# A change to a kernel

A Trainium2 kernel in raw Bass. Each change is traced through the code before it is run; then its result is given, and at the end why.

## The inputs

From the reference program:

~~~python
kernel_name = 'mk_early_fusion_d1_tok_img256_r4_7dc271'
~~~

The reference program's inputs, by name, type and shape:

~~~text
x: float32 [32, 64, 64, 3]
txt: float32 [32, 77, 64]
L0_tok_fc0_w: float32 [3, 64]
L0_tok_fc0_b: float32 [64]
L0_tok_w1r: float32 [4, 64, 64, 16, 16]
L0_tok_w1i: float32 [4, 64, 64, 16, 16]
L0_tok_w2r: float32 [4, 64, 64, 16, 16]
L0_tok_w2i: float32 [4, 64, 64, 16, 16]
L0_tok_pw_w: float32 [4, 64, 64]
L0_tok_pw_b: float32 [4, 64]
L0_tok_gamma: float32 [4, 64]
L0_tok_beta: float32 [4, 64]
L0_tok_fc1_w: float32 [64, 128]
L0_tok_fc1_b: float32 [128]
L0_tok_fc2_w: float32 [128, 1]
L0_tok_fc2_b: float32 [1]
L0_attn_Wqkv: float32 [64, 1536]
L0_attn_bqkv: float32 [1536]
L0_attn_W0: float32 [512, 64]
L0_attn_b0: float32 [64]
L0_ffn_gate_w: float32 [64, 16]
L0_ffn_gate_b: float32 [16]
L0_ffn_w1: float32 [16, 64, 128]
L0_ffn_w2: float32 [16, 64, 128]
L0_ffn_w3: float32 [16, 128, 64]
~~~

## The kernel

This version passes the check below. Parts that the changes do not touch are left out, as marked.

~~~python
import numpy as np
import concourse.bass as bass
from concourse import mybir
from contextlib import ExitStack
IMG, SIDE, CH, WIDTH, LAYERS = 32, 64, 3, 64, 4
M1, M2 = 16, 16
PAIRS = IMG // 2
PX = SIDE * SIDE
KY, KX = 2 * M1, M2
MODES = KY * KX
CHUNKS = 8
CM = MODES // CHUNKS
WP = MODES // 16
HIDDEN1 = 128
TXT, D = 77, 64
SEQ = SIDE + TXT
TOK = IMG * SEQ
EPS = 1e-5
def dft_constants():
# ... lines 20 to 38 left out
    parts = [ident, f1.reshape(128, 64), none, f2.reshape(128, 64), none, i1, avg, i2.reshape(128, 256)]
    return np.concatenate(parts, axis=1).astype(np.float32)
NCONST = 128 + 128 + 128 + 256 + 128 + 256
def build_fno(nc, small, x6, fc0, fc0T, fc0b, wmix, pwT, pwb, gamma, beta, consts, z_d, X_d, G_d, layers=LAYERS):
# ... lines 43 to 45 left out
    with ctx:
        def sb(name, shape, dt=f32):
            return ctx.enter_context(nc.sbuf_tensor(name, shape, dt))
        def sem(name):
            return ctx.enter_context(nc.semaphore(name))
# ... lines 51 to 60 left out
        P = [ctx.enter_context(nc.psum_tensor(f"P{i}", [128, 512], f32)) for i in range(8)]
# ... lines 62 to 85 left out
        rstd, std = small[:, 14:15], small[:, 15:16]
        fc0b4k = small[:, 24:25]
        tmp = small[:, 26:28]
        eps_c, minus = small[:, 28:29], small[:, 29:30]
        S = {n: sem(n) for n in (
# ... lines 91 to 97 left out
        zl = [[sem(f"zl{u}{q}") for q in range(4)] for u in range(2)]
        xl = [sem(f"xl{u}") for u in range(4)]
        gl = [sem(f"gl{u}") for u in range(2)]
        xst = [sem(f"xst{u}") for u in range(2)]
        x0st = [sem(f"x0st{u}") for u in range(4)]
        gst = [sem(f"gst{u}") for u in range(2)]
        yst = [sem(f"yst{u}") for u in range(2)]
# ... lines 105 to 134 left out
        def over_steps(eng, body, last=PAIRS // 2 + 1):
# ... lines 136 to 156 left out
        def _(sp):
# ... lines 158 to 177 left out
            def layer_parameters(l):
                for h in range(2):
                    o = slice(h * 64, h * 64 + 64)
                    sp.dma_start(wbd[o, o], pwT[l]).then_inc(S["s_parload"], 16)
                    for dst, src in ((pwb_c, pwb), (gam_c, gamma), (bet_c, beta)):
                        sp.dma_start(dst[o, :], src[l]).then_inc(S["s_parload"], 16)
# ... lines 184 to 204 left out
            def inv_loads(l, first):
# ... lines 206 to 208 left out
                def step(t, u, q):
                    a = At(t, u, q, 0)
                    inner = not isinstance(a.pair, int)
                    if q == 0 and a.ok:
                        if inner:
                            sp.wait_ge(S["pI1"], l * 64 + a.pair * 4 - 4)
                        for v in range(2):
                            for h in range(2):
                                dst = Gt[u][v * 64:v * 64 + 64, :].rearrange("p (k h o) -> p h k o", h=2, o=WIDTH)[:, h]
                                sp.dma_start(dst, G_s[h, a.t, u, :, :, v]).then_inc(gl[u], 16)
# ... lines 219 to 261 left out
        def _(pool):
# ... lines 263 to 270 left out
            for b in range(PAIRS):
# ... lines 272 to 275 left out
                nc.gpsimd.tensor_tensor(plane(X, 0), plane(X, 2), minus.rearrange("p (a b) -> p a b", a=1).broadcast_to([128, CHUNKS, CM]), ALU.mult).then_inc(S["a0_neg"], 1)
# ... lines 277 to 279 left out
            def inv(l, rows):
                enter(pool, "pool", 3 * l + 2)
                def step(t, u, q):
                    a = At(t, u, q, 4)
                    if a.ok:
                        pool.wait_ge(S["z_hi"], l * 64 + a.s + 1)
                        nc.gpsimd.tensor_tensor(zparts[0:rows, a.q % 2, 1, :], zbuf[a.par][0:rows, a.q * 1024:a.q * 1024 + 1024],
                                                zparts[0:rows, a.q % 2, 0, :], ALU.subtract).then_inc(S["z_split"], 1)
# ... lines 288 to 296 left out
        def _(pe):
            nc.tensor.nop().then_inc(S["pF2"], 1)
            pe.wait_ge(S["s_const"], 32)
            pe.wait_ge(S["x0_load"], 16)
            def tr(out, in_):
# ... lines 302 to 353 left out
            def inv(l, first):
# ... lines 355 to 362 left out
                def step(t, u, q):
# ... lines 364 to 380 left out
                    if a.ok:
                        pe.wait_ge(S["z_split"], l * 64 + a.s + 1)
                        pe.wait_ge(S["eT3"], l * 64 + a.s + 1)
                        for h in range(2):
                            bank = P[4 + 2 * (a.q % 2) + h]
# ... lines 386 to 390 left out
                            for i in range(2):
                                half = bank[:, i * 256:i * 256 + 256]
# ... lines 393 to 401 left out
            def fwd(l):
                enter(pe, "pe", 3 * l)
                def step(t, u, q):
                    a = At(t, u, q, 2)
                    if a.ok:
                        wait(pe, "z_gelu", (l - 1) * 64 + a.s + 1)
                        for h in range(2):
                            wait(pe, "eT1", (l - 1) * 128 + a.s * 2 + h - 1)
                            for i in range(4):
                                o = a.q * 1024 + h * 512 + i * 128
                                last = tr(P[h][:, i * 128:i * 128 + 128], zbuf[a.par][:, o:o + 128])
# ... lines 413 to 424 left out
                    if a.ok:
                        wait(pe, "eF1", (l - 1) * 64 + a.pair * 4 + 4)
                        wait(pe, "eT2", (l - 1) * 64 + a.s)
                        for i in range(4):
                            last = tr(P[2][:, i * 128:i * 128 + 128], A1[a.par][:, (4 * a.q + i) * 128:(4 * a.q + i) * 128 + 128])
# ... lines 430 to 447 left out
        def _(act):
            act.wait_ge(S["s_w0"], 36 * 16)
            for b in range(PAIRS):
# ... lines 451 to 453 left out
                nc.scalar.activation(plane(Xs0[b % 4], 1), P[2 * (b % 2)][:, :].rearrange("p (k m) -> p k m", m=CM), ACT.Copy).then_inc(S["a0_re"], 1)
            leave(act, "act")
            def mix(l):
                enter(act, "act", 3 * l + 1)
                for k in range(KY):
# ... lines 459 to 462 left out
                    nc.scalar.activation(Gs[k % 2][0:64, 512:1024], P[n % 4][0:64, :], ACT.Copy).then_inc(S["eMa"], 1)
                leave(act, "act")
            def inv(l, first):
                enter(act, "act", 3 * l + 2)
                def step(t, u, q):
# ... lines 468 to 480 left out
                    if c.ok:
# ... lines 482 to 486 left out
                        nc.scalar.activation(zparts[0:rows, c.q % 2, 0, :], z, ACT.Copy).then_inc(S["z_hi"], 1)
# ... lines 488 to 498 left out
            def fwd(l):
                enter(act, "act", 3 * l)
                def step(t, u, q):
                    a = At(t, u, q, 0)
                    if a.ok:
                        wait(act, zl[a.par][a.q], z_loads_before(l, "A") + a.t * 16 + 16)
                        o = slice(a.q * 1024, a.q * 1024 + 1024)
                        nc.scalar.activation(zbuf[a.par][:, o], zbuf[a.par][:, o], ACT.Gelu, bias=bbi, scale=bsc).then_inc(S["z_gelu"], 1)
                    a = At(t, u, q, 3)
                    if a.ok:
                        act.wait_ge(S["pF1"], (l - 1) * 64 + a.s + 1)
                        nc.scalar.activation(A1[a.par].rearrange("p (k y) -> p y k", y=SIDE)[:, 16 * a.q:16 * a.q + 16],
                                             P[3 + a.q % 2][:, :].rearrange("p (y k) -> p y k", k=2 * KX), ACT.Copy).then_inc(S["eF1"], 1)
                    a = At(t, u, q, 8)
                    if a.ok and a.q % 2 == 1:
# ... lines 514 to 518 left out
                        nc.scalar.activation(plane_by_kx(Xs[a.par], 1, 8 * g, 8), F[:, 0], ACT.Copy)
                        nc.scalar.activation(plane_by_kx(Xs[a.par], 2, 8 * g, 8), F[:, 1], ACT.Copy)
                        nc.scalar.activation(plane_by_kx(Xs[a.par], 0, 8 * g, 8), F[:, 1], ACT.Copy, scale=-1.0).then_inc(S["eF2"], 1)
# ... lines 522 to 533 left out
        def _(dve):
            chained = [0]
            def link(ins):
                chained[0] += 1
                ins.then_inc(S["chain"], 1)
                dve.wait_ge(S["chain"], chained[0])
            dve.wait_ge(S["s_const"], 32)
            link(nc.vector.tensor_copy(i2h[:, :], i2r))
            link(nc.vector.tensor_tensor(i2l[:, :], i2r, i2h[:, :], ALU.subtract))
            nc.vector.nop().then_inc(S["eF2"], 2)
            for n, (kind, g, h) in enumerate(A0):
# ... lines 545 to 547 left out
                if kind == "T1":
                    dst = hT[g % 2][:, h * 512:h * 512 + 512].rearrange("p (i c) -> p i c", c=128)[:, :, 0:96]
                    src = P[h][:, :].rearrange("p (i c) -> p i c", c=128)[:, :, 0:96]
                elif kind == "F1":
                    dst = A1[0][0:96, :].rearrange("p (k y) -> p y k", y=SIDE)[:, 16 * g:16 * g + 16]
                    src = P[3 + g % 2][0:96, :].rearrange("p (y k) -> p y k", k=2 * KX)
                elif kind == "T2":
                    dst = hT2[g % 2][:, 0:512].rearrange("p (i c) -> p i c", c=128)[:, :, 0:96]
                    src = P[g % 2][:, :].rearrange("p (i c) -> p i c", c=128)[:, :, 0:96]
                else:
                    dst = Xx.rearrange("p (r y k) -> p k r y", r=2, k=KX)[:, 4 * g:4 * g + 4]
                    src = P[3 + g % 2][0:96, 0:256].rearrange("p (k r y) -> p k r y", k=4, r=2)
                nc.vector.tensor_copy(dst, src).then_inc(S["a0_ev"], 1)
            dve.wait_ge(S["s_w0"], 36 * 16)
            link(nc.vector.tensor_scalar(fc0b4k, fc0b_c, float(PX), None, ALU.mult))
            for b in range(PAIRS):
# ... lines 564 to 568 left out
                nc.vector.tensor_tensor(Xs0[b % 4][:, CM:CM + 1], Xs0[b % 4][:, CM:CM + 1], fc0b4k, ALU.add).then_inc(S["a0_dc"], 1)
# ... lines 570 to 578 left out
            def inv(l, first):
# ... lines 580 to 586 left out
                if first:
                    nc.vector.tensor_tensor(bias0, P[6][:, 0:1], pwb_c, ALU.add).then_inc(S["eStat"], 1)
# ... lines 589 to 591 left out
                nc.vector.tensor_tensor(pwl[0:rows, :], pw, pwh[0:rows, :], ALU.subtract).then_inc(S["pw_split"], 1)
                def step(t, u, q):
                    a = At(t, u, q, 5)
                    if a.ok:
# ... lines 596 to 600 left out
                        nc.vector.tensor_tensor(atl, P[2 + a.q % 2][:, :], ath, ALU.subtract).then_inc(S["eT3"], 1)
# ... lines 602 to 616 left out
                link(nc.vector.tensor_tensor(e2, mv[:, 0:1], mv[:, 0:1], ALU.mult))
                nc.vector.tensor_tensor(st2[:, 1:2], mv[:, 1:2], e2, ALU.add).then_inc(S["sAggr"], 1)
                dve.wait_ge(S["pStat"], l + 2)
                link(nc.vector.tensor_copy(tmp, P[0][:, 0:2]))
                link(nc.vector.tensor_tensor(e2, tmp[:, 0:1], tmp[:, 0:1], ALU.mult))
                nc.vector.tensor_tensor(e2, tmp[:, 1:2], e2, ALU.subtract).then_inc(S["sVar"], 1)
                dve.wait_ge(S["sRstd"], l + 1)
                link(nc.vector.reciprocal(rstd, std))
                link(nc.vector.tensor_tensor(bsc, rstd, gam_c, ALU.mult))
                link(nc.vector.tensor_tensor(e2, tmp[:, 0:1], bsc, ALU.mult))
                link(nc.vector.tensor_tensor(bbi, bet_c, e2, ALU.subtract))
# ... lines 628 to 652 left out
PER = TOK // ROWS
# ... lines 654 to 656 left out
NT = 376
EXPERTS, HID = 16, 128
def attention_constants():
# ... lines 660 to 662 left out
    order = np.tile(np.arange(EXPERTS, dtype=np.float64), (96, 1))
    ident = np.eye(128)[0:96]
    return np.concatenate([mask, spread, order, ident], axis=1).astype(np.float32)
NACONST = PER + 128 + EXPERTS + 128
# ... lines 667 to 681 left out
        self.par = (u - back) % 2
# ... lines 683 to 686 left out
def build_head(nc, bsc, bbi, z_d, H_d, txt, fc1, fc1b, fc2, fc2b):
# ... lines 688 to 690 left out
    with ctx:
        sb = lambda name, shape, dt=f32: ctx.enter_context(nc.sbuf_tensor(name, shape, dt))
        sem = lambda name: ctx.enter_context(nc.semaphore(name))
# ... lines 694 to 696 left out
        ghi, glo = sb("hgh", [128, 2, 4, 512], f32r), sb("hgl", [128, 2, 4, 512], f32r)
# ... lines 698 to 702 left out
        one = sb("h1", [128, 1])
        ob, ob2 = sb("hob", [32, 512]), sb("hob2", [32, 512])
        P = [ctx.enter_context(nc.psum_tensor(f"HP{i}", [128, 512], f32)) for i in range(8)]
        zeroed, params, text, parts, chain = sem("h_zeroed"), sem("h_params"), sem("h_text"), sem("h_parts"), sem("h_chain")
        z_in = [[sem(f"h_z{u}{q}") for q in range(4)] for u in range(2)]
        h_ready, z_hi, z_split, hid_done, g_ready, g_hi, g_split, out_done, ob_ready, stored = (
            sem("h_" + n) for n in ("ready", "zhi", "zsplit", "hid_done", "g_ready", "ghi", "gsplit", "out_done", "ob_ready", "stored"))
        half_sum = sem("h_half")
# ... lines 711 to 741 left out
        def _(pool):
            nc.gpsimd.memset(f1[:, :, :], 0.0)
            nc.gpsimd.memset(one[:, :], 1.0)
            nc.gpsimd.memset(fz[:, :], 0.0).then_inc(zeroed, 1)
            pool.wait_ge(zeroed, 1)
            def step(t, u, q):
                a = At(t, u, q, 0)
                if a.ok:
# ... lines 750 to 752 left out
                    nc.gpsimd.tensor_tensor(zhi[:, a.q % 2, :], z, one[:, :].broadcast_to([128, 1024]), ALU.mult).then_inc(z_hi, 1)
                    pool.wait_ge(z_hi, a.s + 1)
                    nc.gpsimd.tensor_tensor(zlo[:, a.q % 2, :], z, zhi[:, a.q % 2, :], ALU.subtract).then_inc(z_split, 1)
# ... lines 756 to 773 left out
        def _(pe):
            pe.wait_ge(parts, 1)
            def step(t, u, q):
                a = At(t, u, q, 1)
                if a.ok:
                    pe.wait_ge(z_split, a.s + 1)
                    for k in range(4):
                        h, o = k // 2, (k % 2) * 512
                        hi, lo = zhi[:, a.q % 2, o:o + 512], zlo[:, a.q % 2, o:o + 512]
                        wait(pe, g_ready, a.s * 4 + k - 3)
                        nc.tensor.matmul(P[k][:, :], f1hi[:, h, :], hi, start=True, stop=False)
                        nc.tensor.matmul(P[k][:, :], f1lo[:, h, :], hi, start=False, stop=False)
                        nc.tensor.matmul(P[k][:, :], f1hi[:, h, :], lo, start=False, stop=True).then_inc(hid_done, 1)
                a = At(t, u, q, 3)
                if a.ok:
                    if a.par == 0 and a.q == 0:
                        wait(pe, ob_ready, a.t)
                    for k in range(4):
                        j = (k // 2) * 16 + a.par * 8 + a.q * 2 + k % 2
                        pe.wait_ge(g_split, a.s * 4 + k + 1)
                        nc.tensor.matmul(P[4][0:64, :], fzr[:, 63 - j:127 - j], ghi[:, a.q % 2, k, :],
# ... lines 795 to 800 left out
        def _(dve):
            chained = [0]
            def link(ins):
                chained[0] += 1
                ins.then_inc(chain, 1)
                dve.wait_ge(chain, chained[0])
            dve.wait_ge(params, 80)
            link(nc.vector.tensor_copy(f1hi[:, :, :], f1[:, :, :]))
            link(nc.vector.tensor_tensor(f1lo[:, :, :], f1[:, :, :], f1hi[:, :, :], ALU.subtract))
            link(nc.vector.tensor_copy(fzr[:, :], fz[:, :]))
            nc.vector.tensor_tensor(fzr[:, 95:96], fz[:, 63:64], fzr[:, 63:64], ALU.subtract).then_inc(parts, 1)
            def step(t, u, q):
                a = At(t, u, q, 1)
                if a.ok:
                    for k in range(4):
# ... lines 816 to 818 left out
                        nc.vector.tensor_copy(ghi[:, a.q % 2, k, :], g[:, a.q % 2, k, :]).then_inc(g_hi, 1)
                        dve.wait_ge(g_hi, a.s * 4 + k + 1)
                        nc.vector.tensor_tensor(glo[:, a.q % 2, k, :], g[:, a.q % 2, k, :], ghi[:, a.q % 2, k, :], ALU.subtract).then_inc(g_split, 1)
                a = At(t, u, q, 3)
                if a.ok and a.par == 1 and a.q == 3:
                    dve.wait_ge(out_done, a.t * 8 + 8)
                    wait(dve, stored, a.t * 64)
                    nc.vector.tensor_scalar(ob2[:, :], P[4][32:64, :], bia[0:32, 1:2], None, ALU.add).then_inc(half_sum, 1)
                    dve.wait_ge(half_sum, a.t + 1)
                    nc.vector.tensor_tensor(ob[:, :], P[4][0:32, :], ob2[:, :], ALU.add).then_inc(ob_ready, 1)
            over_pairs_steps(dve, step)
def layernorm(nc, ALU, AX, link, dve, act_sqrt, H, xn, stat, n=PER):
    mean, var, rstd = stat[:, 0:n], stat[:, n:2 * n], stat[:, 2 * n:3 * n]
    Hv = H.rearrange("p (j d) -> p j d", d=D)
    first, second = xn[:, :, 0:D], xn[:, :, D:2 * D]
    def over_d(x):
        return x.rearrange("p (j o) -> p j o", o=1).broadcast_to([ROWS, n, D])
    link(nc.vector.tensor_reduce(mean, Hv, axis=AX.X, op=ALU.add))
    link(nc.vector.tensor_scalar(mean, mean, 1.0 / D, None, ALU.mult))
    link(nc.vector.tensor_tensor(first, Hv, over_d(mean), ALU.subtract))
    link(nc.vector.tensor_tensor(second, first, first, ALU.mult))
    link(nc.vector.tensor_reduce(var, second, axis=AX.X, op=ALU.add))
    act_sqrt(var, rstd)
    link(nc.vector.reciprocal(rstd, rstd))
    link(nc.vector.tensor_tensor(first, first, over_d(rstd), ALU.mult))
    return nc.vector.tensor_copy(second, first)
def build_attention(nc, H, H_d, wqkv, bqkv, w0, b0, aconst):
# ... lines 846 to 848 left out
    with ctx:
        sb = lambda name, shape, dt=f32: ctx.enter_context(nc.sbuf_tensor(name, shape, dt))
        sem = lambda name: ctx.enter_context(nc.semaphore(name))
        cst = sb("ac", [96, NACONST])
        mask, spread, ident = cst[:, 0:PER], cst[:, PER:PER + 128], cst[:, PER + 128 + EXPERTS:]
        xT = sb("axT", [128, TOK], f32r)
        whi, wlo = sb("awh", [128, 12, 128], f32r), sb("awl", [128, 12, 128], f32r)
        bias = sb("ab", [128, 24])
        VT = sb("aV", [128, HP, TOK])
        QT = sb("aQ", [128, TOK])
        KZ = sb("aKZ", [128, ROWS, 2, 48])
        KZv = KZ[:, :, :, :].rearrange("p (b s) h c -> p b s h c", s=3)
        w0s, b0s = sb("aw0", [128, HP, D]), sb("ab0", [D, 1])
# ... lines 862 to 864 left out
        wraw = QT[:, 0:12 * 128].rearrange("p (c m) -> p c m", c=12)
        xn = VT[0:96, 0:2, :].rearrange("p a n -> p (a n)")[:, 0:PER * 128].rearrange("p (j d) -> p j d", d=128)
        Dg = sb("aD", [96, ROWS, PER])
        oT = QT[0:D, :]
        TILES = [(b, min(b + 9, ROWS)) for b in range(0, ROWS, 9)]
        NTI = len(TILES)
        P = [ctx.enter_context(nc.psum_tensor(f"AP{i}", [128, 512], f32)) for i in range(8)]
        S = {n: sem("at_" + n) for n in ("h", "par", "chain", "var", "rstd", "xn", "tr", "xT", "zero", "qkv", "evA", "evD", "kz", "sc", "max", "exp", "diag", "norm", "sp", "av", "o", "oA", "ot", "done", "whi", "wready")}
# ... lines 873 to 882 left out
        def dests(hp, x, s, r):
            if x == 0:
                yield slice(0, 128), QT[:, :].rearrange("p (r s) -> p s r", s=3)[:, s, r * NT:r * NT + NT]
            elif x == 1:
                for h in range(2):
                    o = slice(h * 64, h * 64 + 64)
                    yield o, KZv[o, r * 8:r * 8 + 8, s, h, 0:PER]
            else:
                yield slice(0, 128), VT[:, hp, :].rearrange("p (b s i) -> p b s i", s=3, i=PER)[:, r * 8:r * 8 + 8, s]
        def tiled(tile, x):
            return tile if x == 0 else tile.rearrange("p (b i) -> p b i", i=PER)
        @block.sync
        def _(sp):
            sp.dma_start(H, H_d.rearrange("i n -> (i n)").rearrange("(p n) -> p n", p=ROWS)).then_inc(S["h"], 16)
            sp.dma_start(cst[:, :], aconst).then_inc(S["par"], 16)
            for h in range(2):
                sp.dma_start(wraw[h * 64:h * 64 + 64], wqkv).then_inc(S["par"], 16)
            sp.dma_start(bias[:, 0:12], bqkv).then_inc(S["par"], 16)
            sp.dma_start(w0s[:, :, :], w0).then_inc(S["par"], 16)
# ... lines 902 to 907 stand in the diff
                    pool.wait_ge(S["sp"], hp * NTI)
                for b in range(IMG):
                    pool.wait_ge(S["exp"], hp * ROWS + b * 3 + 3)
                    own = E[:, b % 2, :].rearrange("p (k n) -> p k n", k=3)[:, :, 0:3 * PER - 2:3]
                    nc.gpsimd.tensor_tensor(Dg[:, b * 3:b * 3 + 3, :], own, mask.rearrange("p (o c) -> p o c", o=1).broadcast_to([96, 3, PER]), ALU.mult).then_inc(S["diag"], 1)
        @block.tensor
        def _(pe):
            pe.wait_ge(S["par"], 96)
            pe.wait_ge(S["xn"], 1)
            for j in range(PER):
                if j >= 8 and j % 4 == 0:
                    pe.wait_ge(S["xT"], j // 4 - 1)
                last = nc.tensor.matmul(P[(j // 4) % 2][:, (j % 4) * 96:(j % 4) * 96 + 96], xn[:, j, :], ident[:, 0:96], start=True, stop=True, is_transpose=True)
# ... lines 921 to 927 stand in the diff
                    if n >= 6:
                        pe.wait_ge(S["evA" if n % 2 == 0 else "evD"], n // 2 - 2)
                    rows = xT[:, x * THIRD + r * NT:x * THIRD + r * NT + NT]
                    nc.tensor.matmul(P[n % 6][:, 0:NT], whi[:, s * HP + hp, :], rows, start=True, stop=False)
                    nc.tensor.matmul(P[n % 6][:, 0:NT], wlo[:, s * HP + hp, :], rows, start=False, stop=True).then_inc(S["qkv"], 1)
                    n += 1
                pe.wait_ge(S["evA"], hp * 18 + 18)
                pe.wait_ge(S["evD"], hp * 18 + 18)
                for b in range(IMG + 6):
                    m = hp * IMG + b
                    if b < IMG:
# ... lines 939 to 944 left out
                    if i is not None:
                        (lo, hi), m = TILES[i], hp * NTI + i
# ... lines 947 to 949 left out
                        nc.tensor.matmul(P[6 + m % 2][:, 0:(hi - lo) * PER], spread, Dg[:, lo:hi, :].rearrange("p b c -> p (b c)"), start=True, stop=True).then_inc(S["sp"], 1)
            for i, (lo, hi) in enumerate(TILES):
# ... lines 952 to 954 left out
                for hp in range(HP):
                    last = nc.tensor.matmul(P[i % 2][0:D, 0:(hi - lo) * PER], w0s[:, hp, :], VT[:, hp, lo * PER:hi * PER], start=hp == 0, stop=hp == HP - 1)
                last.then_inc(S["o"], 1)
            pe.wait_ge(S["oA"], NTI)
            for g in range(6):
                if g >= 2:
                    pe.wait_ge(S["done"], g - 1)
                js = range(g * 8, min(g * 8 + 8, PER))
                for j in js:
                    last = nc.tensor.matmul(P[2 + g % 2][0:96, (j - g * 8) * D:(j - g * 8) * D + D], oT[:, j:j + 1 + PER * 95:PER], ident[0:D, 0:D], start=True, stop=True, is_transpose=True)
                last.then_inc(S["ot"], 1)
        @block.scalar
# ... lines 967 to 973 stand in the diff
                    if n % 2 == 0:
                        act.wait_ge(S["qkv"], n + 1)
                        if n % 36 == 0:
                            act.wait_ge(S["zero"], 1)
                            if hp:
                                act.wait_ge(S["sc"], hp * IMG)
                        c = s * HP + hp + (12 if x == 0 else 0)
                        for rows, dst in dests(hp, x, s, r):
                            last = nc.scalar.activation(dst, tiled(P[n % 6][rows, 0:NT], x), ACT.Identity, bias=bias[rows, c:c + 1], scale=0.125 if x == 0 else 1.0)
                        last.then_inc(S["evA"], 1)
                    n += 1
# ... lines 985 to 992 left out
            for i, (lo, hi) in enumerate(TILES):
                act.wait_ge(S["o"], i + 1)
                dst = oT.rearrange("d (b i s) -> d b s i", i=PER, s=3)[:, lo // 3:hi // 3]
                nc.scalar.activation(dst, P[i % 2][0:D, 0:(hi - lo) * PER].rearrange("d (b s i) -> d b s i", s=3, i=PER), ACT.Identity, bias=b0s[:, :]).then_inc(S["oA"], 1)
        @block.vector
        def _(dve):
            chained = [0]
            def link(ins):
                chained[0] += 1
                ins.then_inc(S["chain"], 1)
                dve.wait_ge(S["chain"], chained[0])
            dve.wait_ge(S["h"], 16)
            link(nc.vector.memset(stat[:, 3 * PER:], EPS))
            def act_sqrt(var, rstd):
                link(nc.vector.tensor_copy(var, var)) if False else None
                nc.vector.nop().then_inc(S["var"], 1)
# ... lines 1009 to 1018 stand in the diff
                dve.wait_ge(S["tr"], g + 1)
                k = min(4, PER - 4 * g)
                src = P[g % 2][:, 0:k * 96].rearrange("d (j p) -> d j p", p=96)
                link(nc.vector.tensor_copy(xv[:, 4 * g:4 * g + k], src))
                nc.vector.tensor_tensor(xv[64:128, 4 * g:4 * g + k], src[64:128], xv[64:128, 4 * g:4 * g + k], ALU.subtract).then_inc(S["xT"], 1)
            n = 0
            for hp in range(HP):
                for x, s, r in groups(hp):
                    if n % 2 == 1:
                        dve.wait_ge(S["qkv"], n + 1)
# ... lines 1029 to 1033 left out
                        for rows, dst in dests(hp, x, s, r):
                            last = nc.vector.tensor_scalar(dst, tiled(P[n % 6][rows, 0:NT], x), bias[rows, c:c + 1], 0.125 if x == 0 else 1.0, ALU.add, ALU.mult)
                        last.then_inc(S["evD"], 1)
                    n += 1
                for b in range(IMG + 6):
# ... lines 1039 to 1043 left out
                    if i is not None:
                        lo, hi = TILES[i]
                        dve.wait_ge(S["exp"], hp * ROWS + hi)
                        link(nc.vector.reciprocal(sums[:, lo:hi], sums[:, lo:hi]))
                        dve.wait_ge(S["diag"], hp * IMG + hi // 3)
                        dd = Dg[:, lo:hi, :]
                        nc.vector.tensor_tensor(dd, dd, sums[:, lo:hi].rearrange("p (b o) -> p b o", o=1).broadcast_to([96, hi - lo, PER]), ALU.mult).then_inc(S["norm"], 1)
                    i = tile_at(b, 7)
                    if i is not None:
                        (lo, hi), m = TILES[i], hp * NTI + i
                        dve.wait_ge(S["evA"], (hp + 1) * 18)
                        dve.wait_ge(S["sp"], m + 1)
                        v = VT[:, hp, lo * PER:hi * PER]
                        nc.vector.tensor_tensor(v, P[6 + m % 2][:, 0:(hi - lo) * PER], v, ALU.mult).then_inc(S["av"], 1)
            for g in range(6):
                dve.wait_ge(S["ot"], g + 1)
                k = min(8, PER - g * 8)
                h = H[:, g * 512:g * 512 + k * D]
                nc.vector.tensor_tensor(h, P[2 + g % 2][0:96, 0:k * D], h, ALU.add).then_inc(S["done"], 1)
def build_moe(nc, H, out, dT_d, gate, gateb, w12, w3, aconst):
    f32, f32r = mybir.dt.float32, mybir.dt.float32r
    ALU, ACT, AX = mybir.AluOpType, mybir.ActivationFunctionType, mybir.AxisListType
    ctx = ExitStack()
    with ctx:
        sb = lambda name, shape, dt=f32: ctx.enter_context(nc.sbuf_tensor(name, shape, dt))
        sem = lambda name: ctx.enter_context(nc.semaphore(name))
        cst = sb("mc", [96, NACONST])
        order, ident = cst[:, PER + 128:PER + 128 + EXPERTS], cst[:, PER + 128 + EXPERTS:]
        xT = sb("mxT", [128, TOK], f32r)
# ... lines 1073 to 1078 stand in the diff
        dTs = sb("mdT", [EXPERTS, TOK])
# ... lines 1080 to 1098 stand in the diff
            for h in range(2):
                sp.dma_start(wraw[h * 64:h * 64 + 64], w12).then_inc(S["par"], 16)
                sp.dma_start(graw[h * 64:h * 64 + 64, :], gate).then_inc(S["par"], 16)
            sp.dma_start(w3s[:, :, :], w3).then_inc(S["par"], 16)
            sp.dma_start(gb[:, :], gateb.broadcast_to([96, EXPERTS])).then_inc(S["par"], 16)
            sp.wait_ge(S["dte"], 12)
            sp.dma_start(dT_d, dTs[:, :]).then_inc(S["dst"], 16)
            sp.wait_ge(S["dst"], 16)
            for n in range(12 * 4):
                t, c = n // 4, n % 4
                if n >= 2:
                    sp.wait_ge(S["hid"], (n - 2) * QE + QE)
                src = dT_d[c * QE:c * QE + QE, t * NT:t * NT + NT].rearrange("(o e) n -> o e n", o=1).broadcast_to([128, QE, NT])
                sp.dma_start(dB[:, n % 2], src).then_inc(dbs[n % 2], 16)
            for g in range(6):
                sp.wait_ge(S["fin"], g + 1)
                k = min(8, PER - g * 8)
                sp.dma_start(out.rearrange("i n -> (i n)").rearrange("(p n) -> p n", p=ROWS)[:, g * 512:g * 512 + k * D], H[:, g * 512:g * 512 + k * D]).then_inc(S["st"], 16)
# ... lines 1117 to 1128 stand in the diff
            pe.wait_ge(S["xn"], 1)
            for j in range(PER):
                if j >= 8 and j % 4 == 0:
                    pe.wait_ge(S["xT"], j // 4 - 1)
                last = nc.tensor.matmul(P[(j // 4) % 2][:, (j % 4) * 96:(j % 4) * 96 + 96], xn[:, j, :], ident[:, 0:96], start=True, stop=True, is_transpose=True)
                if j % 4 == 3 or j == PER - 1:
                    last.then_inc(S["tr"], 1)
            pe.wait_ge(S["xT"], 12)
            pe.wait_ge(S["w"], 1)
            for j in range(PER):
                last = nc.tensor.matmul(P[2 + j // 16][0:96, (j % 16) * 32:(j % 16) * 32 + 32], xT[:, j:j + 1 + PER * 95:PER], ghi[:, :], start=True, stop=True)
            last.then_inc(S["lg"], 1)
            pe.wait_ge(S["rt"], 1)
            for g in range(12):
                if g >= 2:
                    pe.wait_ge(S["dte"], g - 1)
                k = min(4, PER - 4 * g)
# ... lines 1146 to 1169 stand in the diff
                    pe.wait_ge(S["fin"], g - 1)
                for j in range(g * 8, min(g * 8 + 8, PER)):
                    last = nc.tensor.matmul(P[6 + g % 2][0:96, (j - g * 8) * D:(j - g * 8) * D + D], acc[:, j:j + 1 + PER * 95:PER], ident[0:D, 0:D], start=True, stop=True, is_transpose=True)
# ... lines 1173 to 1196 stand in the diff
            def link(ins):
                chained[0] += 1
                ins.then_inc(S["chain"], 1)
                dve.wait_ge(S["chain"], chained[0])
            link(nc.vector.memset(stat[:, 3 * PER:], EPS))
            def act_sqrt(var, rstd):
# ... lines 1203 to 1214 stand in the diff
                k = min(4, PER - 4 * g)
                src = P[g % 2][:, 0:k * 96].rearrange("d (j p) -> d j p", p=96)
# ... lines 1217 to 1229 stand in the diff
                src = P[2 + b][0:96, 0:k * 32].rearrange("p (j w e) -> p j w e", w=2, e=E_)
                link(nc.vector.tensor_copy(lg[:, 16 * b:16 * b + k], src[:, :, 1]))
                link(nc.vector.tensor_tensor(lg[:, 16 * b:16 * b + k], src[:, :, 0], lg[:, 16 * b:16 * b + k], ALU.add))
            link(nc.vector.tensor_tensor(lg, lg, over_j(gb[:, :]), ALU.add))
            link(nc.vector.tensor_reduce(cols[0], lg, axis=AX.X, op=ALU.max))
            nc.vector.tensor_tensor(lg, lg, over_e(cols[0]), ALU.subtract).then_inc(S["lgd"], 1)
            dve.wait_ge(S["lgd"], 2)
            link(nc.vector.tensor_reduce(cols[0], lg, axis=AX.X, op=ALU.add))
            link(nc.vector.reciprocal(cols[0], cols[0]))
            link(nc.vector.tensor_tensor(pr, lg, over_e(cols[0]), ALU.mult))
            link(nc.vector.tensor_copy(rest, pr))
# ... lines 1241 to 1252 stand in the diff
            link(nc.vector.tensor_tensor(pr, pr, one1, ALU.mult))
            nc.vector.tensor_tensor(disp[:, :, :], pr, over_e(cols[1]), ALU.mult).then_inc(S["rt"], 1)
            dv = dTs[:, :].rearrange("e (p j) -> e j p", j=PER)
            for g in range(12):
# ... lines 1257 to 1268 stand in the diff
                h = H[:, g * 512:g * 512 + k * D]
                nc.vector.tensor_tensor(h, P[6 + g % 2][0:96, 0:k * D], h, ALU.add).then_inc(S["fin"], 1)
def build(nc, a, out):
    f32 = mybir.dt.float32
    z_d = nc.dram_tensor("z_d", (PAIRS, 128, PX), f32).ap()
    X_d = nc.dram_tensor("X_d", (CHUNKS, WIDTH, IMG, 3 * CM), f32).ap()
    G_d = nc.dram_tensor("G_d", (IMG, 2, KY, KX * WIDTH), f32).ap()
    H_d = nc.dram_tensor("H_d", (IMG, SEQ * D), f32).ap()
    dT_d = nc.dram_tensor("dT_d", (EXPERTS, TOK), f32).ap()
    with ExitStack() as ctx:
        small = ctx.enter_context(nc.sbuf_tensor("small", [128, 64], f32))
        build_fno(nc, small, a["x6"], a["fc0"], a["fc0T"], a["fc0b"], a["wmix"], a["pwT"], a["pwb"], a["gamma"], a["beta"], a["consts"], z_d, X_d, G_d)
        build_head(nc, small[:, 12:13], small[:, 13:14], z_d, H_d, a["txt"], a["fc1"], a["fc1b"], a["fc2"], a["fc2b"])
        H = ctx.enter_context(nc.sbuf_tensor("H", [ROWS, PER * D], f32))
        build_attention(nc, H[:, :], H_d, a["wqkv"], a["bqkv"], a["w0"], a["b0"], a["aconst"])
        build_moe(nc, H[:, :], out, dT_d, a["gate"], a["gateb"], a["w12"], a["w3"], a["aconst"])
def kernel(**inputs):
# ... lines 1286 to 1294 left out
    wqkv = f["attn_Wqkv"].reshape(D, 3, D, HEADS).transpose(0, 1, 3, 2)
    bqkv = f["attn_bqkv"].reshape(3, D, HEADS).transpose(2, 1, 0).reshape(HP, 128, 3).transpose(1, 2, 0)
    host = {
        "x6": d["x"].reshape(2, PAIRS, PX, CH).transpose(1, 0, 3, 2).reshape(PAIRS, 2 * CH, PX),
        "txt": d["txt"].reshape(IMG, TXT * D),
# ... lines 1300 to 1306 left out
        "wqkv": wqkv.reshape(D, 12, 128), "bqkv": bqkv.reshape(128, 12),
        "w0": f["attn_W0"].reshape(D, HEADS, D).transpose(1, 0, 2).reshape(HP, 128, D).transpose(1, 0, 2),
        "b0": f["attn_b0"].reshape(D, 1),
        "gate": f["ffn_gate_w"], "gateb": f["ffn_gate_b"].reshape(1, EXPERTS),
# ... lines 1311 to 1320 left out
    out = nc.dram_tensor("out_0", (IMG, SEQ * D), _mybir.dt.float32, kind="ExternalOutput").ap()
    build(nc, aps, out)
    r = _run(nc, [arrays], core_ids=[0])
    return r.results[0]["out_0"].reshape(IMG, SEQ, D)
~~~

## The check

Each version is built for the chip and then run in the instruction-level simulator with its race detector on. The run must end, and the outputs must be finite and agree with the reference within bounds. A version can fail by a data race, a semaphore race, a deadlock, NaN or inf, wrong values, a read of memory that it has not written, or a refusal by the build. The simulator fills memory that was never written with NaN and refuses most reads of bytes that still belong to an earlier tile.

## Change 1, to the kernel above

~~~diff
--- before.py
+++ after.py
@@ -902,6 +902,10 @@
             sp.dma_start(b0s[:, :], b0).then_inc(S["par"], 16)
         @block.gpsimd
         def _(pool):
+            pool.wait_ge(S["par"], 96)
+            nc.gpsimd.tensor_copy(whi[:, :, :], wraw).then_inc(S["whi"], 1)
+            pool.wait_ge(S["whi"], 1)
+            nc.gpsimd.tensor_tensor(wlo[:, :, :], wraw, whi[:, :, :], ALU.subtract).then_inc(S["wready"], 1)
             nc.gpsimd.memset(KZ[:, :, :, :], 0.0).then_inc(S["zero"], 1)
             for hp in range(HP):
                 if hp:
@@ -921,7 +925,7 @@
                 if j % 4 == 3 or j == PER - 1:
                     last.then_inc(S["tr"], 1)
             pe.wait_ge(S["xT"], 12)
-            pe.wait_ge(S["wready"], 1)
+            pe.wait_ge(S["wready"], 2)
             n = 0
             for hp in range(HP):
                 for x, s, r in groups(hp):
@@ -967,7 +971,7 @@
         def _(act):
             act.wait_ge(S["var"], 1)
             nc.scalar.activation(stat[:, 2 * PER:3 * PER], stat[:, PER:2 * PER], ACT.Sqrt, bias=stat[:, 3 * PER:3 * PER + 1], scale=1.0 / D).then_inc(S["rstd"], 1)
-            act.wait_ge(S["wready"], 1)
+            act.wait_ge(S["wready"], 2)
             n = 0
             for hp in range(HP):
                 for x, s, r in groups(hp):
@@ -1009,10 +1013,7 @@
                 dve.wait_ge(S["rstd"], 1)
             layernorm(nc, ALU, AX, link, dve, act_sqrt, H, xn, stat).then_inc(S["xn"], 1)
             dve.wait_ge(S["par"], 96)
-            link(nc.vector.tensor_copy(whi[:, :, :], wraw))
             link(nc.vector.tensor_scalar(bias[:, 12:24], bias[:, 0:12], 0.125, None, ALU.mult))
-            link(nc.vector.tensor_tensor(wlo[:, :, :], wraw, whi[:, :, :], ALU.subtract))
-            dve.wait_ge(S["chain"], chained[0])
             nc.vector.nop().then_inc(S["wready"], 1)
             xv = xT[:, :].rearrange("d (p j) -> d j p", j=PER)
             for g in range(12):
@@ -1073,6 +1074,7 @@
         whi, wlo = sb("mwh", [128, EXPERTS, 2 * HID], f32r), sb("mwl", [128, EXPERTS, 2 * HID], f32r)
         ghi = sb("mg", [128, 2 * EXPERTS], f32r)
         w3s = sb("mw3", [128, EXPERTS, D])
+        w3r = sb("mw3r", [128, EXPERTS, 2, D], f32r)
         scr = sb("mscr", [128, 8 * PER * EXPERTS])
         xn = sb("mxn", [96, PER, 128])
         disp = sb("mdisp", [96, PER, EXPERTS])
@@ -1080,19 +1082,23 @@
         oT = dTs
         acc = sb("macc", [D, TOK])
         dB = sb("mdB", [128, 2, EXPERTS // 4, NT])
-        s1 = sb("ms1", [128, 2, NT])
-        hid = sb("mhid", [128, 3, NT])
+        s1 = sb("ms1", [128, 3, NT])
+        hid = sb("mhid", [128, 7, NT])
+        hhi, hlo = sb("mhh", [128, 4, NT], f32r), sb("mhl", [128, 4, NT], f32r)
+        acc2 = sb("macc2", [D, NT])
         stat = sb("mst", [96, 3 * PER + 1])
         small = sb("msm", [96, 4 * PER])
         gb = sb("mgb", [96, EXPERTS])
         wraw = scr[:, 0:EXPERTS * 2 * HID].rearrange("p (e m) -> p e m", e=EXPERTS)
         graw = scr[:, EXPERTS * 2 * HID:EXPERTS * 2 * HID + EXPERTS]
         P = [ctx.enter_context(nc.psum_tensor(f"MP{i}", [128, 512], f32)) for i in range(8)]
-        S = {n: sem("m_" + n) for n in ("par", "chain", "var", "rstd", "xn", "tr", "xT", "w", "lg", "lgd", "rt", "dt", "dte", "dst", "h", "silu", "prod", "hid", "acc", "accd", "ot", "fin", "st")}
+        S = {n: sem("m_" + n) for n in ("par", "chain", "var", "rstd", "xn", "tr", "xT", "w", "wh", "lg", "lgd", "rt", "dt", "dte", "dst", "h", "silu", "prod", "hid", "acc", "accd", "acch", "hi", "lo", "ot", "fin", "st")}
         dbs = [sem(f"m_db{u}") for u in range(2)]
         block = ctx.enter_context(nc.Block())
         STEPS = 12 * EXPERTS
         QE = EXPERTS // 4
+        H_BANKS = ((0, 1, 6), (2, 3, 7))
+        HI, LO, W3 = 4, 5, 7
         @block.sync
         def _(sp):
             sp.dma_start(cst[:, :], aconst).then_inc(S["par"], 16)
@@ -1117,12 +1123,18 @@
             sp.wait_ge(S["st"], 96)
         @block.gpsimd
         def _(pool):
+            pool.wait_ge(S["par"], 112)
+            parts = ((graw, ghi[:, 0:EXPERTS], ghi[:, EXPERTS:]), (wraw, whi[:, :, :], wlo[:, :, :]), (w3s[:, :, :], w3r[:, :, 0], w3r[:, :, 1]))
+            for i, (raw, hi, lo) in enumerate(parts):
+                nc.gpsimd.tensor_copy(hi, raw).then_inc(S["wh"], 1)
+                pool.wait_ge(S["wh"], i + 1)
+                nc.gpsimd.tensor_tensor(lo, raw, hi, ALU.subtract).then_inc(S["w"], 1)
             for n in range(STEPS):
                 q = n // QE
                 pool.wait_ge(S["prod"], n + 1)
                 if n % QE == 0:
                     pool.wait_ge(dbs[q % 2], (q // 2 + 1) * 16)
-                nc.gpsimd.tensor_tensor(hid[:, n % 3, :], hid[:, n % 3, :], dB[:, q % 2, n % QE, :], ALU.mult).then_inc(S["hid"], 1)
+                nc.gpsimd.tensor_tensor(hid[:, n % 7, :], hid[:, n % 7, :], dB[:, q % 2, n % QE, :], ALU.mult).then_inc(S["hid"], 1)
         @block.tensor
         def _(pe):
             pe.wait_ge(S["par"], 112)
@@ -1146,24 +1158,27 @@
                 for i in range(k):
                     last = nc.tensor.matmul(P[5 + g % 2][0:EXPERTS, i * 96:i * 96 + 96], disp[:, 4 * g + i, :], ident[:, 0:96], start=True, stop=True, is_transpose=True)
                 last.then_inc(S["dt"], 1)
-            for n in range(STEPS + 3):
+            pe.wait_ge(S["w"], 3)
+            pe.wait_ge(S["dte"], 12)
+            for n in range(STEPS + W3):
                 if n < STEPS:
                     t, e = n // EXPERTS, n % EXPERTS
                     x = xT[:, t * NT:t * NT + NT]
-                    if n >= 2:
-                        pe.wait_ge(S["prod"], n - 1)
+                    if n >= 3:
+                        pe.wait_ge(S["prod"], n - 2)
                     for k in range(2):
-                        o = slice(k * HID, k * HID + HID)
-                        nc.tensor.matmul(P[2 * k + n % 2][:, 0:NT], whi[:, e, o], x, start=True, stop=False)
-                        nc.tensor.matmul(P[2 * k + n % 2][:, 0:NT], wlo[:, e, o], x, start=False, stop=True).then_inc(S["h"], 1)
-                m = n - 3
+                        o, bank = slice(k * HID, k * HID + HID), P[H_BANKS[k][n % 3]]
+                        nc.tensor.matmul(bank[:, 0:NT], whi[:, e, o], x, start=True, stop=False)
+                        nc.tensor.matmul(bank[:, 0:NT], wlo[:, e, o], x, start=False, stop=True).then_inc(S["h"], 1)
+                m = n - W3
                 if m >= 0:
                     t, e = m // EXPERTS, m % EXPERTS
-                    pe.wait_ge(S["hid"], m + 1)
+                    pe.wait_ge(S["lo"], m + 1)
                     if e == 0 and t >= 2:
                         pe.wait_ge(S["accd"], t - 1)
-                    last = nc.tensor.matmul(P[4 + t % 2][0:D, 0:NT], w3s[:, e, :], hid[:, m % 3, :], start=e == 0, stop=e == EXPERTS - 1)
-                    last.then_inc(S["acc"], 1)
+                    w = w3r[:, e, :, :].rearrange("p w d -> p (w d)")
+                    nc.tensor.matmul(P[4 + t % 2][:, 0:NT], w, hhi[:, m % 4, :], start=e == 0, stop=False)
+                    nc.tensor.matmul(P[4 + t % 2][:, 0:NT], w, hlo[:, m % 4, :], start=False, stop=e == EXPERTS - 1).then_inc(S["acc"], 1)
             pe.wait_ge(S["accd"], 12)
             for g in range(6):
                 if g >= 2:
@@ -1173,24 +1188,32 @@
                 last.then_inc(S["ot"], 1)
         @block.scalar
         def _(act):
+            def half_sum(t):
+                act.wait_ge(S["acc"], (t + 1) * EXPERTS)
+                if t:
+                    act.wait_ge(S["accd"], t)
+                nc.scalar.activation(acc2[:, :], P[4 + t % 2][D:2 * D, 0:NT], ACT.Copy).then_inc(S["acch"], 1)
             act.wait_ge(S["var"], 1)
             nc.scalar.activation(stat[:, 2 * PER:3 * PER], stat[:, PER:2 * PER], ACT.Sqrt, bias=stat[:, 3 * PER:3 * PER + 1], scale=1.0 / D).then_inc(S["rstd"], 1)
             act.wait_ge(S["lgd"], 1)
             lg = scr[0:96, 0:PER * EXPERTS]
             nc.scalar.activation(lg, lg, ACT.Exp).then_inc(S["lgd"], 1)
-            for n in range(STEPS):
+            for n in range(STEPS + LO):
+                if n < STEPS:
+                    act.wait_ge(S["h"], 2 * n + 1)
+                    if n >= 3:
+                        act.wait_ge(S["prod"], n - 2)
+                    nc.scalar.activation(s1[:, n % 3, :], P[H_BANKS[0][n % 3]][:, 0:NT], ACT.Silu).then_inc(S["silu"], 1)
+                m = n - HI
+                if 0 <= m < STEPS:
+                    act.wait_ge(S["hid"], m + 1)
+                    if m >= 4:
+                        act.wait_ge(S["acc"], m - 3)
+                    nc.scalar.activation(hhi[:, m % 4, :], hid[:, m % 7, :], ACT.Copy).then_inc(S["hi"], 1)
                 t, e = n // EXPERTS, n % EXPERTS
-                act.wait_ge(S["h"], 2 * n + 1)
-                if n >= 2:
-                    act.wait_ge(S["prod"], n - 1)
-                nc.scalar.activation(s1[:, n % 2, :], P[n % 2][:, 0:NT], ACT.Silu).then_inc(S["silu"], 1)
-                if e == 2 and t >= 1:
-                    pass
-                if e == 6 and t >= 1:
-                    act.wait_ge(S["acc"], t * EXPERTS)
-                    nc.scalar.activation(acc[:, (t - 1) * NT:t * NT], P[4 + (t - 1) % 2][0:D, 0:NT], ACT.Copy).then_inc(S["accd"], 1)
-            act.wait_ge(S["acc"], 12 * EXPERTS)
-            nc.scalar.activation(acc[:, 11 * NT:12 * NT], P[5][0:D, 0:NT], ACT.Copy).then_inc(S["accd"], 1)
+                if e == 7 and t >= 1:
+                    half_sum(t - 1)
+            half_sum(11)
         @block.vector
         def _(dve):
             chained = [0]
@@ -1203,12 +1226,6 @@
                 nc.vector.nop().then_inc(S["var"], 1)
                 dve.wait_ge(S["rstd"], 1)
             layernorm(nc, ALU, AX, link, dve, act_sqrt, H, xn[:, :, :], stat).then_inc(S["xn"], 1)
-            dve.wait_ge(S["par"], 112)
-            link(nc.vector.tensor_copy(whi[:, :, :], wraw))
-            link(nc.vector.tensor_tensor(wlo[:, :, :], wraw, whi[:, :, :], ALU.subtract))
-            link(nc.vector.tensor_copy(ghi[:, 0:EXPERTS], graw))
-            link(nc.vector.tensor_tensor(ghi[:, EXPERTS:], graw, ghi[:, 0:EXPERTS], ALU.subtract))
-            nc.vector.nop().then_inc(S["w"], 1)
             xv = xT[:, :].rearrange("d (p j) -> d j p", j=PER)
             for g in range(12):
                 dve.wait_ge(S["tr"], g + 1)
@@ -1217,13 +1234,14 @@
                 link(nc.vector.tensor_copy(xv[:, 4 * g:4 * g + k], src))
                 nc.vector.tensor_tensor(xv[64:128, 4 * g:4 * g + k], src[64:128], xv[64:128, 4 * g:4 * g + k], ALU.subtract).then_inc(S["xT"], 1)
             n, E_ = PER * EXPERTS, EXPERTS
-            arr = [scr[0:96, i * n:i * n + n].rearrange("p (j e) -> p j e", e=E_) for i in range(8)]
-            lg, pr, hit, idx, one1, one2, rest, tmp = arr
+            arr = [scr[0:96, i * n:i * n + n].rearrange("p (j e) -> p j e", e=E_) for i in range(7)]
+            lg, pr, hit, idx, one1, one2, rest = arr
             cols = [small[:, i * PER:i * PER + PER] for i in range(4)]
             def over_e(x):
                 return x.rearrange("p (j o) -> p j o", o=1).broadcast_to([ROWS, PER, E_])
             def over_j(x):
                 return x.rearrange("p (o e) -> p o e", o=1).broadcast_to([ROWS, PER, E_])
+            dve.wait_ge(S["w"], 2)
             dve.wait_ge(S["lg"], 1)
             for b in range(3):
                 k = min(16, PER - 16 * b)
@@ -1241,12 +1259,11 @@
             for top, one in ((cols[1], one1), (cols[2], one2)):
                 link(nc.vector.tensor_reduce(top, rest, axis=AX.X, op=ALU.max))
                 link(nc.vector.tensor_tensor(hit, rest, over_e(top), ALU.is_equal))
-                link(nc.vector.tensor_scalar(idx, hit, -float(E_), float(E_), ALU.mult, ALU.add))
-                link(nc.vector.tensor_tensor(idx, idx, over_j(order), ALU.add))
+                link(nc.vector.scalar_tensor_tensor(idx, hit, -float(E_), over_j(order), ALU.mult, ALU.add))
                 link(nc.vector.tensor_reduce(cols[3], idx, axis=AX.X, op=ALU.min))
                 link(nc.vector.tensor_tensor(one, idx, over_e(cols[3]), ALU.is_equal))
-                link(nc.vector.tensor_scalar(tmp, one, -2.0, None, ALU.mult))
-                link(nc.vector.tensor_tensor(rest, rest, tmp, ALU.add))
+                if one is one1:
+                    link(nc.vector.scalar_tensor_tensor(rest, one, -2.0, rest, ALU.mult, ALU.add))
             link(nc.vector.tensor_tensor(cols[1], cols[1], cols[2], ALU.add))
             link(nc.vector.reciprocal(cols[1], cols[1]))
             link(nc.vector.tensor_tensor(one1, one1, one2, ALU.add))
@@ -1257,12 +1274,24 @@
                 dve.wait_ge(S["dt"], g + 1)
                 k = min(4, PER - 4 * g)
                 nc.vector.tensor_copy(dv[:, 4 * g:4 * g + k], P[5 + g % 2][0:EXPERTS, 0:k * 96].rearrange("e (j p) -> e j p", p=96)).then_inc(S["dte"], 1)
-            for m in range(STEPS):
-                dve.wait_ge(S["h"], 2 * m + 2)
-                dve.wait_ge(S["silu"], m + 1)
-                if m >= 3:
-                    dve.wait_ge(S["acc"], m - 2)
-                nc.vector.tensor_tensor(hid[:, m % 3, :], P[2 + m % 2][:, 0:NT], s1[:, m % 2, :], ALU.mult).then_inc(S["prod"], 1)
+            def whole_sum(t):
+                dve.wait_ge(S["acch"], t + 1)
+                nc.vector.tensor_tensor(acc[:, t * NT:(t + 1) * NT], P[4 + t % 2][0:D, 0:NT], acc2[:, :], ALU.add).then_inc(S["accd"], 1)
+            for n in range(STEPS + LO):
+                if n < STEPS:
+                    dve.wait_ge(S["h"], 2 * n + 2)
+                    dve.wait_ge(S["silu"], n + 1)
+                    if n >= 7:
+                        dve.wait_ge(S["lo"], n - 6)
+                    nc.vector.tensor_tensor(hid[:, n % 7, :], P[H_BANKS[1][n % 3]][:, 0:NT], s1[:, n % 3, :], ALU.mult).then_inc(S["prod"], 1)
+                m = n - LO
+                if m >= 0:
+                    dve.wait_ge(S["hi"], m + 1)
+                    nc.vector.tensor_tensor(hlo[:, m % 4, :], hid[:, m % 7, :], hhi[:, m % 4, :], ALU.subtract).then_inc(S["lo"], 1)
+                t, e = n // EXPERTS, n % EXPERTS
+                if e == 9 and t >= 1:
+                    whole_sum(t - 1)
+            whole_sum(11)
             for g in range(6):
                 dve.wait_ge(S["ot"], g + 1)
                 k = min(8, PER - g * 8)
~~~

### Trace

1. The hunks in order.
   - Attention Pool: new `par` wait, then `whi` and `wlo` built from `wraw`, bumping `whi` and `wready`.
   - Attention PE and ACT wait for `wready` 2. DVE drops its `whi`/`wlo` build.
   - MoE allocations: `w3r`, `hhi`, `hlo` and `acc2` are new; `s1` goes from 2 to 3 slots and `hid` from 3 to 7. Semaphores `wh`, `acch`, `hi`, `lo` are added. `H_BANKS` takes banks 0,1,6 and 2,3,7.
   - MoE Pool builds hi/lo of the gate, `w12` and `w3`; `hid` is indexed modulo 7.
   - MoE PE: waits `w` 3 and `dte` 12, lag 7, two f32r matmuls per expert into all 128 partitions.
   - MoE ACT: `half_sum`, three-slot silu, and the `hhi` copy at lag 4.
   - MoE DVE: weight build removed with its `par` wait; `w` 2 wait; `tmp` gone; `scalar_tensor_tensor`; `hlo` at lag 5; `whole_sum`.

2. Attention `wready`. Can the wait for 2 be met by the wrong pair? Only `nc.vector.nop().then_inc(S["wready"], 1)` and the Pool subtract bump it, once each in the printed lines, so 2 needs both. The nop stands behind `link(...)`, whose wait covers the `bias[:, 12:24]` write. The six loads give `par` 96, which Pool awaits before reading `wraw`. `wraw` lies in `QT`; ACT overwrites `QT` only after `wready` 2, and DVE only after `qkv`, which PE raises after its own wait. That closes the alias. The removed `chain` wait repeated what `link` does.

3. Pool ordering across its cores. The Trainium skill's GPSIMD page says consecutive Pool instructions are not a barrier between Q7 cores. Here `pool.wait_ge(S["whi"], 1)` sits between copy and subtract, and the MoE loop has `wait_ge(S["wh"], i + 1)`. Operands are all SBUF. The KZ memset now follows, and ACT still awaits `zero`. The DVE lines around its KZ writes are partly left out (1029 to 1033), so no verdict rests there.

4. Does a Pool `tensor_copy` into f32r round? The head uses a multiply by `one` for the same purpose. The Trainium skill does not say how this copy treats f32r. If it did not round, `lo` would be zero and precision would fall. The printed code casts with a copy on DVE and ACT; this stays a residual doubt without a line showing failure.

5. SBUF bytes per partition in MoE. Old: cst 1276, xT 18048, whi and wlo 32768, ghi 128, w3s 4096, scr 24064, xn 24064, disp 3008, dTs 18048, acc 18048, dB 12032, s1 3008, hid 4512, stat 568, small 752, gb 64, H 12032, outer small 256: 176772. Growth: w3r 8192, s1 1504, hid 6016, hhi and hlo 12032, acc2 1504: 29248. New total is 206020, against about 212992 usable. It fits with about 6,800 bytes spare.

6. Weights in MoE. DMAs into `par`: cst, four weight halves, w3s, gb, seven in all, 112. Pool bumps `w` after the gate (1), `w12` (2), `w3` (3). PE reads `ghi` after 1 and the rest after 3. DVE writes `lg` and the others over `scr`, where `wraw` and `graw` lived; `dve.wait_ge(S["w"], 2)` comes first. The lost `par` wait covered `gb` and `order`; `w` 2 implies `par` 112, so it is carried. Seven arrays end at 5264 of 6016 elements.

7. Routing arithmetic. New `idx = -16*hit + order`; old had +16 more. The minimum and equality pick the same expert, exactly in small integers. Omitting the second `rest` update harms nothing, since `rest` is not read after it. The operands start at partition 0, so the two-quadrant hang does not arise.

8. Bank reuse. At n=2 PE takes banks 6 and 7; bank 6 held dT results, and `dte` 12 is awaited. Banks 2 to 4 held logits, read before `rt`. At n=3, `prod` >= 1 means product 0 is done, which followed silu 0, so banks 0 and 2 are free. At n=191 `prod` 189 covers index 188. `s1[n%3]` has the same wait on ACT.

9. `hid`, `hhi`, `hlo`. At n=7 DVE awaits `lo` 1, so `hlo` 0 has read slot 0, after `hhi` 0 and Pool. At m=4 ACT awaits `acc` 1, so both matmuls of 0 have read `hhi[0]` and `hlo[0]`; DVE's write of `hlo` 4 follows `hi` 5. PE reads after `lo` m+1. Closed for every trip.

10. Deadlock. At ACT trip n the needs are `prod` index n-3, `hid` index n-4, `acc` index n-8. PE issues acc n-8 in its trip n-1, needing `lo` n-8 from DVE trip n-3. DVE trip n needs `hi` n-5 from ACT trip n-1. PE trip n needs `lo` n-7 from DVE trip n-2. Every edge points backward. In the tail, ACT and DVE run to n=196, giving m up to 191 (ACT excludes 192); PE runs to n=198, also m=191.

11. Accumulation. Rows 0:64 receive W_hi times both parts of `hid`, rows 64:128 receive W_lo times both; their sum is right. `w3r` flattened is 128 columns, output 376 columns in one bank, one group per bank. At n=16t+7 ACT runs `half_sum(t-1)`, awaiting `acc` 16t, raised in PE trip 16t+6. DVE trip 16t+9 awaits `acch` t. PE at tile t awaits `accd` t-1, so tile t-2 has left its bank. `acc2` is overwritten only after `accd` t. After the loops, t=12 has e at most 4, so tile 11 is summed once.

12. Same bank, two engines: ACT reads partitions 64:128 and DVE 0:64 of bank 4 or 5. The skill's PSUM page counts collisions per bank and quadrant; besides, `acch` separates them. The final transposes into banks 6 and 7 follow `accd` 12, which on in-order DVE comes behind all products and `lo` waits.

13. No fault stands. The riskiest new access is the overwriting of `hhi`/`hlo` slots under running matmuls, closed by `act.wait_ge(S["acc"], m - 3)` with `hi` passing the order to DVE. The remaining doubts are Pool's cast to f32r and the SBUF margin. The forecast is a pass.

Verdict before the run: it passes the check (chance of passing: 80 in 100).

### Result

The version passed the check.

## Why change 1 passed

A near version failed with a data race:

~~~text
PsumBankConflict: PSUM bank conflict (core 0): DVE READ(MP6) and the earlier PE WRITE(MP6) both use PSUM bank 6, partitions 0-31, and nothing orders them: the earlier instruction is PE instruction #15219 and engine DVE is only synchronized with PE instructions through #15209.
Prior Instruction I-20732 :  PE Matmult out=[dt.float32@MP6_set:[[512, 128], [1, 376]]] in=[dt.float32r@mxT_set:[[4512, 128], [1, 376]], dt.float32r@mwl_set+512:[[4096, 128], [1, 128]]] start_tensor_calc=False stop_tensor_calc=True tile_size=(128, 128) tile_position=(0, 0)  update:S[m_h]++1
[cut]
~~~

From that version to this one (the hunks that bear on the fault; 13 others are left out):

~~~diff
--- before.py
+++ after.py
@@ -1158,4 +1159,6 @@
                     last = nc.tensor.matmul(P[5 + g % 2][0:EXPERTS, i * 96:i * 96 + 96], disp[:, 4 * g + i, :], ident[:, 0:96], start=True, stop=True, is_transpose=True)
                 last.then_inc(S["dt"], 1)
+            pe.wait_ge(S["w"], 3)
+            pe.wait_ge(S["dte"], 12)
             for n in range(STEPS + W3):
                 if n < STEPS:
~~~

The most fragile place is the handover of bank 6 to the expert matmuls; bank 7 has no earlier use in the MoE block. `H_BANKS = ((0, 1, 6), (2, 3, 7))` sends trip n=2, k=0 into bank 6, while, without a wait, DVE may still be evacuating the dispatch transposes from `P[5 + g % 2]`. For g=11 that is bank 6, read on 16 partitions.

Inside the transpose loop PE waits only for `dte` g-1, so at g=11 for 10, which covers reads up to g=9. The trip's own wait starts at `if n >= 3`, so n=2 has none. The line that closes it is `pe.wait_ge(S["dte"], 12)`.

The near version lacks that line. Its message names a DVE read of MP6 and a PE write taking `mwl_set+512`, which is expert 2, first half, with `mxT_set` at offset 0, which is tile 0, hence n=2; DVE is synchronized only through #15209. The DVE instruction is cut off; likely it is the g=11 evacuation.

The rule is in the message and in the Trainium skill's PSUM page: two engines on one bank and quadrant must be ordered. By that page an overlap raises an error and corrupts the read; not run on a chip. The kernel before the change put these matmuls only in `P[2 * k + n % 2]`, banks 0 to 3.

The trace in hindsight. The forecast was right. Step 8 decided it: "bank 6 held dT results, and `dte` 12 is awaited" is exactly the pair in the near version's message, though step 13 ranked the `hhi`/`hlo` slots as the riskier access.

Step 10 is false in "Every edge points backward": ACT trip n waits for `h` 2n+1 from PE trip n, and DVE trip n waits for `silu` n+1 from ACT trip n. These same-trip edges run PE, ACT, DVE, so no cycle forms and the conclusion stands.

Step 4 was left open as a guess; the pass shows the Pool casts meet the check's bounds in the simulator, nothing about the chip. Step 5's fit is confirmed by the build. Step 3 left the KZ lines unjudged because they are not printed.

To carry over. When a loop's rotation takes in PSUM banks that an earlier phase used, check the first trip that enters each new bank, before the loop's own reuse waits begin, for a wait on the earlier phase's last evacuation.
